# A change to a kernel

A Trainium2 kernel in raw Bass. Each change is traced through the code before it is run; then its result is given, and at the end why.

## The inputs

From the reference program:

~~~python
kernel_name = 'mk_gnn_preln_d2_gnn_r8_6b074a'
~~~

The reference program's inputs, by name, type and shape:

~~~text
x: float32 [1250, 512]
src: int32 [21250]
dst: int32 [21250]
edge_attr_128: float32 [21250, 128]
L0_gnn_Wl0: float32 [512, 512]
L0_gnn_bl0: float32 [512]
L0_gnn_Wr0: float32 [512, 512]
L0_gnn_Wl1: float32 [512, 512]
L0_gnn_bl1: float32 [512]
L0_gnn_Wr1: float32 [512, 512]
L1_gnn_W1: float32 [512, 640]
L1_gnn_b1: float32 [512]
L1_gnn_W2: float32 [512, 512]
L1_gnn_b2: float32 [512]
L1_gnn_W_ih: float32 [1536, 512]
L1_gnn_W_hh: float32 [1536, 512]
L1_gnn_b_ih: float32 [1536]
L1_gnn_b_hh: float32 [1536]
L1_gnn_gamma: float32 [512]
L1_gnn_beta: float32 [512]
L1_gnn_run_mean: float32 [512]
L1_gnn_run_var: float32 [512]
~~~

## The kernel

This version passes the check below. Parts that the changes do not touch are left out, as marked.

~~~python
import concourse.bass as bass
from concourse import mybir
from contextlib import ExitStack
P = 128
N = 1250
D = 512
ED = 128
E = 21250
NT = -(-N // P)
NP = NT * P
LAST = N - (NT - 1) * P
KC = D // P
ET = -(-E // P)
FULL = E // P
TAIL = E - FULL * P
U = 3
TC = 172
ROWS2 = ET - P
EPS = 1e-5
NG = 14
GT = 12
GP = GT // 2
NPAIR = (ET - 1) // 2
PAIRS_OF = [min(GP, NPAIR - g * GP) for g in range(NG)]
BASE_MAX = NP - P
NW = 10
GB = 5
EB = 4
MB = 3
JOBS = []
# ... lines 31 to 56 left out
JOB = {name: i for i, name in enumerate(JOBS)}
LN_CHUNKS = [(0, NT), (0, NT - 2), (NT - 2, NT)]
STAGED = ["Wl0", "Wr0", "Wl1", "Wr1", "W1a", "W2", "ih_r", "hh_r", "ih_n", "hh_n", "ih_z", "hh_z"]
LAST_JOB = {w: JOB[(w, KC - 1)] for w in STAGED}
LAST_JOB["W1a"] = JOB[("W1b", 0)]
SLOT = {"Wl0": "A", "Wr0": "B", "Wl1": "A", "Wr1": "B", "W1a": "A", "W1b": "E", "W2": "B", "ih_r": "A",
        "hh_r": "C", "ih_n": "B", "hh_n": "A", "ih_z": "C", "hh_z": "B"}
def build_gnn(nc, x, src, dst, edge_attr, Wl0, bl0, Wr0, Wl1, bl1, Wr1, W1, b1, W2, b2, W_ih, W_hh,
              b_ih, b_hh, gamma, beta, run_mean, run_var, out, p_table, h_stash, xh_stash):
    f32, f32r, f16, i32 = mybir.dt.float32, mybir.dt.float32r, mybir.dt.float16, mybir.dt.int32
    ALU, ACT, AX = mybir.AluOpType, mybir.ActivationFunctionType, mybir.AxisListType
# ... lines 68 to 71 left out
    with ExitStack() as ctx:
        KB = 1024
        top = [nc.sbuf_base + (-nc.sbuf_base) % 32]
        def region(nbytes):
            at = top[0]
            top[0] += nbytes
            assert top[0] <= nc.sbuf_usable_end, (top[0], nc.sbuf_usable_end)
            return at
        class Part:
            def __init__(self, start, nbytes):
                self.at, self.end = start, start + nbytes
            def __call__(self, name, shape, dt):
                size = mybir.dt.size(dt)
                for s in shape[1:]:
                    size *= s
                size += (-size) % 32
                t = nc.alloc_sbuf_tensor_at(name, shape, dt, offset=self.at)
                self.at += size
                assert self.at <= self.end, (name, self.at - self.end)
                return t
        def part(nbytes):
            return Part(region(nbytes), nbytes)
        misc = part(13 * KB + KB // 4)
        ident = misc("ident", [P, P], f32)
        iota = misc("iota", [P, P], f32)
# ... lines 97 to 115 left out
        base_b = misc("base_b", [P, NG], f32)
        dstR = misc("dstR", [P, NG * GT], f32)
        dstX = misc("dstX", [P, ET], f32)
        window = misc("window", [P, NW], f32)
        tab2 = misc("tab2", [1, 32], i32)
        sums = misc("sums", [P, 3, NT], f32)
        feat = part(40 * KB)
        feat_at = feat.at
# ... lines 124 to 134 left out
        AT = sage("AT", [P, NT, NP], f32)
# ... lines 136 to 156 left out
        gline = rows("gline", [P, 4], f32)
        gkey = rows("gkey", [P, NG * GT], f32)
        last_base = rows("last_base", [P, 1], f32)
# ... lines 160 to 166 left out
        line_i = rows("line_i", [1, 2, 32], i32)
        def inside(at, nbytes):
            return Part(big + int(at * KB), int(nbytes * KB))
        before = inside(0, 20)
        h2 = before("h2", [P, NT, D], f32)
        in_m = inside(0, 24)
        m = [in_m(f"m{j}", [P, 2 * D], f32) for j in range(MB)]
        Racc = inside(24, 22)("Racc", [P, KC, NP], f32)
        edge = inside(46, 24)
        ea = [edge(f"ea{j}", [P, 2, ED], f32) for j in range(EB)]
        eaT_hi = [edge(f"eaT_hi{j}", [P, 2 * P], f32r) for j in range(MB)]
        eaT_lo = [edge(f"eaT_lo{j}", [P, 2 * P], f32r) for j in range(MB)]
        hot = [edge(f"hot{j}", [P, 2 * P], f32) for j in range(MB)]
        Rtmp = [edge(f"Rtmp{j}", [P, D], f32) for j in range(2)]
        ones_f = edge("ones_f", [P, P], f32)
        diag = [edge(f"diag{j}", [P, P], f32) for j in range(2)]
        zeros = edge("zeros", [P, D], f16)
        RT_lo = inside(0, 20)("RT_lo", [P, KC, NP], f32r)
        RT_hi = inside(46, 20)("RT_hi", [P, KC, NP], f32r)
        in_ta = inside(20, 4)
# ... lines 187 to 194 left out
        u_lo = Part(x_at, 20 * KB)("u_lo", [P, NT, D], f32r)
        rn = Part(x_at, 20 * KB)("rn", [P, NT, D], f32)
        in_xs = Part(x_at, 20 * KB)
        gathered = [in_xs(f"gathered{j}", [P, 2 * D], f32) for j in range(GB)]
        tmps = part(12 * KB)
        tmp_at = tmps.at
        va = [tmps(f"va{j}", [P, D], f32) for j in range(2)]
# ... lines 202 to 219 left out
        ps = ctx.enter_context(nc.psum_tensor("ps", [P, 8 * D], f32))
        bank = [ps[:, b * D:(b + 1) * D] for b in range(8)]
# ... lines 222 to 224 left out
        names = """idx_zero idx_loaded x_loaded const ends_made tables ends_bcast tile_tables
            reach_made reach_T tab_ready tab2_ready hot_ready hot_used counts_done counts_out ln_stats ln_sqrt ln_ready
            h_made staged tr_pe tr_hi tr_lo u_done u_out sv_done z_made g_made x1_made
            h2_made p_done p_made xh_made h_stored xh_stored bias_loaded bias_sqrt
            u_lo u_whole sums_made
            ea_T ea_hi ea_lo q_done q_used m_made hot_made summed racc_zero
            R_out R_T R_added RT_hi RT_lo diag_made cntb_done cntb_out agg_done agg_f agg_hi agg_lo
            x_ea x_idx x_gathered x_T x_hi x_lo x_q x_add x_m x_hot x_summed x_R_out x_R_T x_R_added
            r_done r_sum r_made n_done n_hn n_mul n_bias n_sum n_made z_done z_sum z_gate z_diff z_mul
            z_base z_out dve_chain pool_chain gate gate_bias n_bias_loaded""".split()
        S = {n: ctx.enter_context(nc.semaphore("s_" + n)) for n in names}
        x_again = [ctx.enter_context(nc.semaphore(f"s_x_again{j}")) for j in range(2)]
        p_stored = [ctx.enter_context(nc.semaphore(f"s_p_stored{j}")) for j in range(2)]
        ea_loaded = [ctx.enter_context(nc.semaphore(f"s_ea_loaded{j}")) for j in range(EB)]
        p_gathered = [ctx.enter_context(nc.semaphore(f"s_p_gathered{j}")) for j in range(GB)]
        h_loaded = [ctx.enter_context(nc.semaphore(f"s_h_loaded{j}")) for j in range(2)]
        xh_loaded = [ctx.enter_context(nc.semaphore(f"s_xh_loaded{j}")) for j in range(2)]
        out_stored = [ctx.enter_context(nc.semaphore(f"s_out_stored{j}")) for j in range(2)]
        block = ctx.enter_context(nc.Block())
        class Visits:
            def __init__(self, eng):
                self.eng, self.base, self.at = eng, [], []
            def load(self, c):
                if not self.at:
                    self.at.append(self.eng.value_load(tab[0:1, 16:17], min_val=1, max_val=700))
                while len(self.base) <= c:
                    k = len(self.base)
                    self.base.append(self.eng.value_load(tab[0:1, k:k + 1], min_val=-U * 700, max_val=ET))
                    self.at.append(self.eng.value_load(tab[0:1, 17 + k:18 + k], min_val=2, max_val=700))
            def of(self, c):
                self.load(c)
                return self.base[c], self.at[c], self.at[c + 1]
        def first_tile(eng, v, base):
            return nc.s_assert_within(eng.snap(v * U + base), 0, TC - U,
                                      skip_runtime_bounds_check_because="the tile tables bound the visits")
        class Rest:
            def __init__(self, eng):
                self.eng = eng
                eng.wait_ge(S["tab2_ready"], 1)
                self.windows = eng.value_load(tab2[0:1, 0:1], min_val=1, max_val=NW)
                self.tiles = eng.value_load(tab2[0:1, 1:2], min_val=1, max_val=ET)
            def tile(self, i):
                return nc.s_assert_within(self.eng.snap(i * -1 + (ET - 1)), 0, ET - 1,
                                          skip_runtime_bounds_check_because="the loop counts the tiles")
        XE, XM, XG, XT = NPAIR % EB, NPAIR % MB, NPAIR % GB, NPAIR % 2
        XQ = psQ[XT][:, 0:D]
        XR = psQ[XT][:, D:2 * D]
        @block.sync
        def _(sp):
# ... lines 274 to 284 left out
            def stage_weights(w):
                if STAGED.index(w):
                    sp.wait_ge(S["tr_pe"], LAST_JOB[STAGED[STAGED.index(w) - 1]] + 1)
                rows_of = weight_rows[w]
                sp.dma_start(stage[:, :, 0:rows_of.shape[1]], rows_of.rearrange("(b p) k -> p b k", p=P))\
                  .then_inc(S["staged"], 16)
# ... lines 291 to 318 left out
            with sp.Fori(0, rest.windows) as w:
                with sp.Fori(0, rest.tiles) as i:
                    t = rest.tile(i)
# ... lines 322 to 349 left out
        def _(pool):
            chain = [0]
            def link(ins):
                chain[0] += 1
                ins.then_inc(S["pool_chain"], 1)
                pool.wait_ge(S["pool_chain"], chain[0])
# ... lines 356 to 381 left out
                pool.wait_ge(S["h2_made"], n + 1)
                pool.wait_ge(S["x1_made"], n + 1)
                pool.tensor_tensor(xt[:, n, :], x1[:, n, :], h2[:, n, :], ALU.add).then_inc(S["xh_made"], 1)
            pool.memset(zeros[:, :], 0.0)
            pool.memset(Racc[:, :, :], 0.0).then_inc(S["racc_zero"], 1)
            pool.wait_ge(S["xh_stored"], 16 * NT)
            pool.wait_ge(p_stored[0], 16 * (NT // 2))
            pool.wait_ge(p_stored[1], 16 * (NT // 2))
            for n in range(NPAIR):
                b = n % GB
                if n >= GB:
                    pool.wait_ge(S["m_made"], n - GB + 1)
                for j in range(2):
                    pool.indirect_dma_start(
# ... lines 396 to 398 left out
            rest = Rest(pool)
            pool.wait_ge(S["m_made"], NPAIR - GB + 1)
            with pool.Fori(0, rest.windows) as w:
                with pool.Fori(0, rest.tiles) as i:
                    v = w * ET + i
                    pool.wait_ge(S["x_summed"], v + 1)
                    pool.sem_inc(S["gate"], 1)
                    t = rest.tile(i)
                    pool.tensor_copy(idx[:, :], srcI[:, bass.ds(t, 1)]).then_inc(S["x_idx"], 1)
# ... lines 408 to 429 left out
        def _(act):
# ... lines 431 to 435 left out
            def ln_root(k):
                act.wait_ge(S["ln_stats"], k + 1)
                a, b = LN_CHUNKS[k]
                act.activation(ln[:, 1, a:b], ln[:, 0, a:b], ACT.Sqrt).then_inc(S["ln_sqrt"], 1)
            def hi_part(name, k):
                j = JOB[(name, k)]
                act.wait_ge(S["tr_pe"], j + 1)
                if name in ("h", "g", "h2"):
                    o = hT_hi[:, k, :]
                elif name == "W1b":
                    o = W1b_hi[:, :]
                else:
                    o = slot[SLOT[name]][0][:, k, :]
                i = psT[j % 2][:, :]
                act.activation(o, i, ACT.Copy).then_inc(S["tr_hi"], 1)
# ... lines 451 to 464 left out
            def make_h(c):
                if c < 2:
                    act.wait_ge(S["ln_ready"], 1)
                else:
                    act.wait_ge(S["tr_pe"], JOB[("h", c - 2)] + 1)
                act.activation(ht[c % 2][:, :], xt[:, c, :], ACT.Relu, bias=shift[:, c:c + 1],
                               scale=rstd[:, c:c + 1]).then_inc(S["h_made"], 1)
# ... lines 472 to 493 left out
            def u_out(layer, n):
                act.wait_ge(S["u_done"], layer * NT + n + 1)
                act.activation(u_hi[:, n, :], bank[n % 2], ACT.Copy).then_inc(S["u_out"], 1)
# ... lines 497 to 516 left out
            def reload_x(n):
                act.dma_start(ht[n % 2][0:P if n < NT - 1 else LAST, :], x[n * P:min((n + 1) * P, N), :])\
                   .then_inc(x_again[n % 2], 16)
# ... lines 520 to 532 left out
            def make_h2(n):
                act.activation(h2[:, n, :], x1[:, n, :], ACT.Relu, bias=shift[:, n:n + 1],
                               scale=rstd[:, n:n + 1]).then_inc(S["h2_made"], 1)
            def store_p(n):
                act.wait_ge(S["p_made"], n + 1)
                act.dma_start(p_table[n * P:(n + 1) * P, :], va[n % 2][:, :]).then_inc(p_stored[n % 2], 16)
            act.wait_ge(S["tab2_ready"], 1)
            def hi_of_edges(n):
                act.wait_ge(S["ea_T"], n + 1)
                if n >= MB:
                    act.wait_ge(S["q_done"], n - MB + 1)
                act.activation(eaT_hi[n % MB][:, :], psT[n % 2][:, 0:2 * P], ACT.Copy).then_inc(S["ea_hi"], 1)
            def relu_messages(n):
                act.wait_ge(S["q_used"], n + 1)
                if n >= MB:
                    act.wait_ge(S["summed"], n - MB + 1)
                act.activation(m[n % MB][:, :], gathered[n % GB][:, :], ACT.Relu).then_inc(S["m_made"], 1)
            def take_window(g):
                act.wait_ge(S["summed"], min(GP * (g + 1), NPAIR))
                if g >= 2:
                    act.wait_ge(S["R_T"], g - 1)
                act.activation(Rtmp[g % 2][:, :], bank[4], ACT.Copy).then_inc(S["R_out"], 1)
            make_h2(0)
            make_h2(1)
            for n in range(NT):
# ... lines 558 to 577 left out
            hi_of_edges(2)
            act.wait_ge(S["h_stored"], 16 * NT)
            for n in range(NPAIR):
                if n >= GP + 2 and (n - 2) % GP == 0:
                    take_window((n - 2) // GP - 1)
                if n + 3 < NPAIR:
                    hi_of_edges(n + 3)
                relu_messages(n)
            rest = Rest(act)
            act.wait_ge(S["q_done"], NPAIR - MB + 1)
            act.wait_ge(S["summed"], NPAIR - MB + 1)
            act.wait_ge(S["R_T"], NG - 1)
            with act.Fori(0, rest.windows) as w:
                with act.Fori(0, rest.tiles) as i:
                    v = w * ET + i
                    act.wait_ge(S["x_T"], v + 2)
                    act.activation(eaT_hi[XM][:, 0:P], psT[XT][:, 0:P], ACT.Copy).then_inc(S["x_hi"], 1)
                    act.wait_ge(S["x_add"], v + 1)
                    act.activation(m[XM][:, 0:D], gathered[XG][:, 0:D], ACT.Relu).then_inc(S["x_m"], 1)
                    act.wait_ge(S["x_summed"], v + 2)
                    act.activation(Rtmp[XT - 1][:, :], XR, ACT.Copy).then_inc(S["x_R_out"], 1)
            take_window(NG - 1)
            act.wait_ge(S["R_added"], NG)
            for i in range(6):
                nb, half = i // 2, i % 2
                w = min(D, NP - nb * D)
                act.activation(RT_hi[:, 2 * half:2 * half + 2, nb * D:nb * D + w],
                               Racc[:, 2 * half:2 * half + 2, nb * D:nb * D + w], ACT.Copy).then_inc(S["RT_hi"], 1)
            for i in range(3 * KC):
                nb, oc = i // KC, i % KC
                act.wait_ge(S["agg_f"], i + 1)
                act.wait_ge(S["agg_done"], KC * (nb + 1))
                w = min(D, NP - nb * D)
                act.activation(RT_hi[:, oc, nb * D:nb * D + w], ta[i % 2][:, 0:w], ACT.Copy).then_inc(S["agg_hi"], 1)
                if i == 3:
                    act.wait_ge(S["RT_lo"], 6)
                    for k in range(KC):
                        hi_part("hh_r", k)
# ... lines 616 to 637 left out
        def _(dve):
            chain = [0]
            def link(ins):
                chain[0] += 1
                ins.then_inc(S["dve_chain"], 1)
                dve.wait_ge(S["dve_chain"], chain[0])
# ... lines 644 to 693 left out
            dve.scalar_tensor_tensor(tab[0:1, 0:NT], line[0:1, 4, 15:15 + NT], -float(U), line[0:1, 0, 0:NT],
                                     ALU.mult, ALU.add).then_inc(S["tab_ready"], 1)
            link(dve.tensor_scalar(base_b[:, :], gends[:, 0, :], float(BASE_MAX), None, ALU.min))
            link(dve.tensor_tensor(gends[:, 2, :], gends[:, 1, :], base_b[:, :], ALU.subtract))
            link(dve.tensor_reduce(gline[:, 0:1], gends[:, 2, :], AX.X, ALU.max))
            link(dve.tensor_scalar(gline[:, 1:2], gline[:, 0:1], float(P - 1), None, ALU.is_le))
            dve.tensor_scalar(tab2[0:1, 0:1], gline[0:1, 1:2], float(1 - NW), float(NW), ALU.mult, ALU.add)
            dve.tensor_scalar(tab2[0:1, 1:2], gline[0:1, 1:2], float(1 - ET), float(ET), ALU.mult, ALU.add)
            dve.tensor_copy(tab2[0:1, 2:2 + NG], base_b[0:1, :])
            link(dve.tensor_tensor(last_base[:, :], base_b[:, NG - 1:NG], gline[:, 1:2], ALU.mult))
            dve.wait_ge(S["const"], 2)
            dve.tensor_copy(tab2[0:1, 16:16 + NW], window[0:1, :])
            link(dve.tensor_tensor(gkey[:, :].rearrange("p (g t) -> p g t", t=GT),
                                   dstF[:, 0:NG * GT].rearrange("p (g t) -> p g t", t=GT),
                                   base_b[:, :].unsqueeze(2).to_broadcast([P, NG, GT]), ALU.subtract))
            dve.tensor_copy(tab2[0:1, 16:17], last_base[0:1, :])
            dve.tensor_scalar(dstX[:, :], dstF[:, 0:ET], last_base[:, 0:1], None, ALU.subtract)
            link(dve.tensor_scalar(dstR[:, :], gkey[:, :], 1.0, gline[:, 1:2], ALU.add, ALU.mult))
            dve.tensor_scalar(dstR[:, :], dstR[:, :], 1.0, None, ALU.subtract).then_inc(S["tab2_ready"], 1)
            def ln_begin(k):
                a, b = LN_CHUNKS[k]
                dve.tensor_scalar(ln[:, 0, a:b], mv[:, a:b, 1], EPS, None, ALU.add).then_inc(S["ln_stats"], 1)
            def ln_finish(k):
                a, b = LN_CHUNKS[k]
                dve.wait_ge(S["ln_sqrt"], k + 1)
                link(dve.reciprocal(ln[:, 2, a:b], ln[:, 1, a:b]))
                link(dve.tensor_tensor(ln[:, 3, a:b], ln[:, 2, a:b], ln[:, 2, a:b], ALU.mult))
                link(dve.tensor_tensor(ln[:, 4, a:b], ln[:, 3, a:b], ln[:, 0, a:b], ALU.mult))
                link(dve.tensor_scalar(ln[:, 5, a:b], ln[:, 4, a:b], -0.5, 1.5, ALU.mult, ALU.add))
                link(dve.tensor_tensor(rstd[:, a:b], ln[:, 5, a:b], ln[:, 2, a:b], ALU.mult))
                dve.scalar_tensor_tensor(shift[:, a:b], mv[:, a:b, 0], -1.0, rstd[:, a:b], ALU.mult, ALU.mult)\
                   .then_inc(S["ln_ready"], 1)
            def lo_part(name, k):
                j = JOB[(name, k)]
                dve.wait_ge(S["tr_hi"], j + 1)
                if name in ("h", "g", "h2"):
                    hi, lo = (t[:, k, :] for t in (hT_hi, hT_lo))
                elif name == "W1b":
                    hi, lo = W1b_hi[:, :], W1b_lo[:, :]
                else:
                    hi, lo = (t[:, k, :] for t in slot[SLOT[name]])
                i = psT[j % 2][:, :]
                dve.tensor_tensor(lo, i, hi.bitcast(f32), ALU.subtract).then_inc(S["tr_lo"], 1)
# ... lines 737 to 765 left out
            def u_whole(layer):
                dve.wait_ge(S["u_lo"], (layer + 1) * NT)
                with dve.If(exact > 0):
                    for n in range(NT):
                        dve.tensor_tensor(u_all[:, n, :], u_hi[:, n, :].bitcast(f32), u_lo[:, n, :].bitcast(f32),
                                          ALU.add)
                dve.drain().then_inc(S["u_whole"], 1)
            def u_lo_of(layer, n):
                dve.wait_ge(S["u_out"], layer * NT + n + 1)
                dve.tensor_tensor(u_lo[:, n, :], bank[n % 2], u_hi[:, n, :].bitcast(f32), ALU.subtract)\
                   .then_inc(S["u_lo"], 1)
# ... lines 777 to 795 left out
            def sage_sum(layer, n):
                dve.wait_ge(S["sv_done"], layer * NT + n + 1)
                if layer == 0 and n >= 2:
                    dve.wait_ge(S["g_made"], n - 1)
                link(dve.tensor_tensor(va[n % 2][:, :], bank[4 + n % 2], (bl0_b, bl1_b)[layer][:, :], ALU.add))
                dve.scalar_tensor_tensor(za[n % 2][:, :], bank[2 + n % 2], rcnt[:, n:n + 1], va[n % 2][:, :],
                                         ALU.mult, ALU.add).then_inc(S["z_made"], 1)
# ... lines 803 to 814 left out
            def stats(n):
                dve.wait_ge(S["x1_made"], n + 1)
                link(dve.bn_stats(bn6[:, n, :], x1[:, n, :]))
                return dve.bn_aggr(mv[:, n, :], bn6[:, n, :])
# ... lines 819 to 835 left out
            def lo_of_edges(n):
                dve.wait_ge(S["ea_hi"], n + 1)
                if n >= MB:
                    dve.wait_ge(S["q_done"], n - MB + 1)
                dve.tensor_tensor(eaT_lo[n % MB][:, :], psT[n % 2][:, 0:2 * P], eaT_hi[n % MB][:, :].bitcast(f32),
                                  ALU.subtract).then_inc(S["ea_lo"], 1)
            def add_gathered(n):
                dve.wait_ge(S["q_done"], n + 1)
                dve.wait_ge(p_gathered[n % GB], 32 * (n // GB + 1))
                dve.tensor_tensor(gathered[n % GB][:, :], psQ[n % 2], gathered[n % GB][:, :], ALU.add)\
                   .then_inc(S["q_used"], 1)
            def one_hot(n):
                if n >= MB:
                    dve.wait_ge(S["summed"], n - MB + 1)
                for j in range(2):
                    last = dve.tensor_scalar(hot[n % MB][:, j * P:(j + 1) * P], iota[:, :],
                                             dstR[:, 2 * n + j:2 * n + j + 1], None, ALU.is_equal)
                last.then_inc(S["hot_made"], 1)
            def add_window(g):
                base = dve.value_load(tab2[0:1, 2 + g:3 + g], min_val=0, max_val=BASE_MAX)
                dve.wait_ge(S["R_T"], g + 1)
                if g:
                    dve.wait_ge(S["R_added"], g)
                else:
                    dve.wait_ge(S["racc_zero"], 1)
                o = Racc[:, :, bass.ds(base, P)]
                dve.tensor_tensor(o, bank[5].rearrange("p (k n) -> p k n", k=KC), o, ALU.add).then_inc(S["R_added"], 1)
            def diagonal(c):
                if c >= 2:
                    dve.wait_ge(S["cntb_done"], c - 1)
                dve.tensor_scalar(diag[c % 2][:, :], ident[:, :], cnt[:, c:c + 1], None, ALU.mult)\
                   .then_inc(S["diag_made"], 1)
            def cntb_copy(q):
                w = min(D, NP - q * D)
                dve.wait_ge(S["cntb_done"], min(NT, KC * (q + 1)))
                dve.tensor_copy(cntb[:, q * D:q * D + w], bank[(3, 4, 2)[q]][:, 0:w]).then_inc(S["cntb_out"], 1)
            lo_part("h2", 0)
            lo_part("h2", 1)
            dve.memset(ones_f[:, :], 1.0).then_inc(S["diag_made"], 1)
            diagonal(0)
            link(stats(NT - 1))
# ... lines 877 to 899 left out
            lo_of_edges(0)
            lo_of_edges(1)
            lo_of_edges(2)
            for n in range(NPAIR):
                add_gathered(n)
                one_hot(n)
                if n + 3 < NPAIR:
                    lo_of_edges(n + 3)
                if n >= GP + 2 and (n - 2) % GP == 0:
                    add_window((n - 2) // GP - 1)
            rest = Rest(dve)
            dve.wait_ge(S["q_done"], NPAIR - MB + 1)
            dve.wait_ge(S["R_added"], NG - 1)
            dve.wait_ge(S["summed"], NPAIR - MB + 1)
            with dve.Fori(0, rest.windows) as w:
                at = dve.value_load(tab2[0:1, bass.ds(dve.snap(w + 16), 1)], min_val=0, max_val=BASE_MAX)
                with dve.Fori(0, rest.tiles) as i:
                    v = w * ET + i
                    t = rest.tile(i)
                    dve.tensor_scalar(hot[XM][:, 0:P], iota[:, :], window[:, bass.ds(w, 1)], dstX[:, bass.ds(t, 1)],
                                      ALU.add, ALU.is_equal).then_inc(S["x_hot"], 1)
                    dve.wait_ge(S["x_hi"], v + 1)
                    dve.tensor_tensor(eaT_lo[XM][:, 0:P], psT[XT][:, 0:P], eaT_hi[XM][:, 0:P].bitcast(f32),
                                      ALU.subtract).then_inc(S["x_lo"], 1)
                    dve.wait_ge(S["x_q"], v + 1)
                    dve.wait_ge(S["x_gathered"], v * 16 + 16)
                    dve.tensor_tensor(gathered[XG][:, 0:D], XQ, gathered[XG][:, 0:D], ALU.add).then_inc(S["x_add"], 1)
                    dve.wait_ge(S["x_R_T"], v + 1)
                    o = Racc[:, :, bass.ds(at, P)]
                    dve.tensor_tensor(o, XR.rearrange("p (k n) -> p k n", k=KC), o, ALU.add)\
                       .then_inc(S["x_R_added"], 1)
                    dve.wait_ge(S["x_R_added"], v + 2)
            add_window(NG - 1)
            for i in range(6):
                nb, half = i // 2, i % 2
                w = min(D, NP - nb * D)
                dve.wait_ge(S["RT_hi"], i + 1)
                dve.tensor_tensor(RT_lo[:, 2 * half:2 * half + 2, nb * D:nb * D + w],
                                  Racc[:, 2 * half:2 * half + 2, nb * D:nb * D + w],
                                  RT_hi[:, 2 * half:2 * half + 2, nb * D:nb * D + w].bitcast(f32), ALU.subtract)\
                   .then_inc(S["RT_lo"], 1)
            def agg_lo(i):
                nb, oc = i // KC, i % KC
                w = min(D, NP - nb * D)
                dve.wait_ge(S["agg_hi"], i + 1)
                dve.tensor_tensor(RT_lo[:, oc, nb * D:nb * D + w], ta[i % 2][:, 0:w],
                                  RT_hi[:, oc, nb * D:nb * D + w].bitcast(f32), ALU.subtract)\
                   .then_inc(S["agg_lo"], 1)
# ... lines 948 to 971 left out
            def n_sum(n):
                dve.wait_ge(S["n_bias"], n + 1)
                if n >= 2:
                    dve.wait_ge(S["n_made"], n - 1)
                dve.tensor_tensor(te[n % 2][:, :], bank[2 + n % 2], ta[n % 2][:, :], ALU.add).then_inc(S["n_sum"], 1)
# ... lines 977 to 1012 left out
        def _(pe):
# ... lines 1014 to 1045 left out
            def product(o, lhs, rhs, start=True, stop=True):
                for kc in range(KC):
                    for p, (a, b) in enumerate(((0, 0), (0, 1), (1, 0))):
                        last = pe.matmul(o, lhs[a](kc), rhs[b](kc), start=start and kc == 0 and p == 0,
                                         stop=stop and kc == KC - 1 and p == 2)
                return last
            def nodes(t, n):
                if t is RT:
                    return tuple((lambda kc, y=y: y[:, kc, n * P:(n + 1) * P]) for y in t)
                return tuple((lambda kc, y=y: y[:, n, kc * P:(kc + 1) * P]) for y in t)
            def weights(name):
                return tuple((lambda kc, y=y: y[:, kc, :]) for y in slot[SLOT[name]])
# ... lines 1058 to 1064 left out
            for c in range(NT):
                if c >= 2:
                    pe.wait_ge(S["counts_out"], c - 1)
                A = psA[c % 2]
# ... lines 1069 to 1087 left out
            def product_u(layer, n):
                i = layer * NT + n
                if i >= 2:
                    pe.wait_ge(S["u_lo"], i - 1)
                pe.wait_ge(S["tr_lo"], JOB[(("h", "g")[layer], n)] + 1)
                product(bank[n % 2], nodes(hT, n), weights(f"Wl{layer}")).then_inc(S["u_done"], 1)
# ... lines 1094 to 1142 left out
            def transpose_edges(n):
                b = n % EB
                pe.wait_ge(ea_loaded[b], 16 * (n // EB + 1))
                if n >= 2:
                    pe.wait_ge(S["ea_lo"], n - 1)
                for j in range(2):
                    last = pe.transpose(psT[n % 2][:, j * P:(j + 1) * P], ea[b][:, j, :], ident[:, :])
                last.then_inc(S["ea_T"], 1)
            def multiply_edges(n):
                hi, lo = eaT_hi[n % MB], eaT_lo[n % MB]
                pe.wait_ge(S["ea_lo"], n + 1)
                if n >= 2:
                    pe.wait_ge(S["q_used"], n - 1)
                for j in range(2):
                    o, e = psQ[n % 2][:, j * D:(j + 1) * D], slice(j * P, (j + 1) * P)
                    pe.matmul(o, hi[:, e], W1b_hi[:, :], start=True, stop=False)
                    pe.matmul(o, hi[:, e], W1b_lo[:, :], start=False, stop=False)
                    last = pe.matmul(o, lo[:, e], W1b_hi[:, :], start=False, stop=True)
                last.then_inc(S["q_done"], 1)
            def sum_messages(n):
                g, i = n // GP, n % GP
                pe.wait_ge(S["m_made"], n + 1)
                pe.wait_ge(S["hot_made"], n + 1)
                if i == 0 and g:
                    pe.wait_ge(S["R_out"], g)
                for j in range(2):
                    last = pe.matmul(bank[4], hot[n % MB][:, j * P:(j + 1) * P], m[n % MB][:, j * D:(j + 1) * D],
                                     start=i == 0 and j == 0, stop=i == PAIRS_OF[g] - 1 and j == 1)
                last.then_inc(S["summed"], 1)
            def turn_window(g):
                pe.wait_ge(S["R_out"], g + 1)
                if g:
                    pe.wait_ge(S["R_added"], g)
                for b in range(KC):
                    last = pe.transpose(bank[5][:, b * P:(b + 1) * P], Rtmp[g % 2][:, b * P:(b + 1) * P], ident[:, :])
                last.then_inc(S["R_T"], 1)
            pe.sem_inc(S["x_T"], 1)
            pe.sem_inc(S["x_summed"], 1)
            pe.sem_inc(S["x_R_added"], 1)
            def job_h2(n):
                pe.wait_ge(S["h2_made"], n + 1)
                job("h2", n)
            job_h2(0)
            for n in range(NT):
# ... lines 1187 to 1193 left out
                product(bank[n % 2], nodes(hT, n), weights("W1a")).then_inc(S["p_done"], 1)
                pe.wait_ge(S["diag_made"], n + 2)
                pe.matmul(bank[(3, 4, 2)[n // KC]][:, (n % KC) * P:(n % KC + 1) * P], ones_f[:, :],
                          diag[n % 2][:, :], start=True, stop=True).then_inc(S["cntb_done"], 1)
            for k in range(KC):
                job("ih_r", k)
# ... lines 1200 to 1202 left out
            pe.wait_ge(S["p_made"], NT)
            pe.wait_ge(S["cntb_out"], 3)
            multiply_edges(0)
            transpose_edges(2)
            for n in range(NPAIR):
                if n + 3 < NPAIR:
                    transpose_edges(n + 3)
                if n + 1 < NPAIR:
                    multiply_edges(n + 1)
                if n >= GP + 2 and (n - 2) % GP == 0:
                    turn_window((n - 2) // GP - 1)
                if n >= 2:
                    sum_messages(n - 2)
            rest = Rest(pe)
            pe.wait_ge(S["ea_lo"], NPAIR - 1)
            pe.wait_ge(S["q_used"], NPAIR - 1)
            with pe.Fori(0, rest.windows) as w:
                with pe.Fori(0, rest.tiles) as i:
                    v = w * ET + i
                    pe.wait_ge(S["x_ea"], v * 16 + 16)
                    pe.transpose(psT[XT][:, 0:P], ea[XE][:, 0, :], ident[:, :]).then_inc(S["x_T"], 1)
                    pe.wait_ge(S["x_lo"], v + 1)
                    pe.matmul(XQ, eaT_hi[XM][:, 0:P], W1b_hi[:, :], start=True, stop=False)
                    pe.matmul(XQ, eaT_hi[XM][:, 0:P], W1b_lo[:, :], start=False, stop=False)
                    pe.matmul(XQ, eaT_lo[XM][:, 0:P], W1b_hi[:, :], start=False, stop=True).then_inc(S["x_q"], 1)
                    pe.wait_ge(S["x_m"], v + 1)
                    pe.wait_ge(S["x_hot"], v + 1)
                    pe.wait_ge(S["x_R_added"], v + 1)
                    pe.matmul(XR, hot[XM][:, 0:P], m[XM][:, 0:D], start=True, stop=True).then_inc(S["x_summed"], 1)
                    pe.wait_ge(S["x_R_out"], v + 1)
                    for b in range(KC):
                        last = pe.transpose(XR[:, b * P:(b + 1) * P], Rtmp[XT - 1][:, b * P:(b + 1) * P], ident[:, :])
                    last.then_inc(S["x_R_T"], 1)
            sum_messages(NPAIR - 2)
            sum_messages(NPAIR - 1)
            turn_window(NG - 1)
            w2 = slot[SLOT["W2"]]
            for i in range(3 * KC):
                nb, oc = i // KC, i % KC
                w = min(D, NP - nb * D)
                if oc == 0:
                    pe.wait_ge(S["RT_lo"], 2 * (nb + 1))
                if i >= 6:
                    pe.wait_ge(S["agg_f"], i - 5)
                product(bank[i % 6][:, 0:w], tuple((lambda kc, y=y: y[:, kc, oc * P:(oc + 1) * P]) for y in w2),
                        tuple((lambda kc, y=y: y[:, kc, nb * D:nb * D + w]) for y in RT)).then_inc(S["agg_done"], 1)
                if 4 <= i < 4 + KC:
                    job("hh_r", i - 4)
            def r_state(n):
                if n >= 2:
                    pe.wait_ge(S["r_sum"], n - 1)
                product(bank[n % 2], nodes(hT, n), weights("hh_r"), stop=False)
            pe.wait_ge(S["tr_lo"], LAST_JOB["hh_r"] + 1)
            pe.wait_ge(S["agg_f"], 8)
            r_state(0)
            r_state(1)
# ... lines 1259 to 1266 left out
            def n_input(n):
                if n >= 2:
                    pe.wait_ge(S["n_sum"], n - 1)
                product(bank[2 + n % 2], nodes(RT, n), weights("ih_n"))
# ... lines 1271 to 1281 left out
            def z_input(n):
                if n >= 2:
                    pe.wait_ge(S["z_sum"], n - 1)
                product(bank[n % 2], nodes(RT, n), weights("ih_z"), stop=False)
# ... lines 1286 to 1295 left out
_INS = ['x', 'src', 'dst', 'edge_attr_128', 'L0_gnn_Wl0', 'L0_gnn_bl0', 'L0_gnn_Wr0', 'L0_gnn_Wl1', 'L0_gnn_bl1',
        'L0_gnn_Wr1', 'L1_gnn_W1', 'L1_gnn_b1', 'L1_gnn_W2', 'L1_gnn_b2', 'L1_gnn_W_ih', 'L1_gnn_W_hh',
        'L1_gnn_b_ih', 'L1_gnn_b_hh', 'L1_gnn_gamma', 'L1_gnn_beta', 'L1_gnn_run_mean', 'L1_gnn_run_var']
def kernel(**inputs):
# ... lines 1300 to 1305 left out
    for name in _INS:
        a = _np.ascontiguousarray(inputs[name])
        arrays[f"in_{name}"] = a
        args.append(nc.dram_tensor(f"in_{name}", a.shape, _mybir.dt.from_np(a.dtype), kind="ExternalInput").ap())
    f32 = _mybir.dt.float32
    args.append(nc.dram_tensor("out_0", (N, D), f32, kind="ExternalOutput").ap())
    args.append(nc.dram_tensor("p_table", (NP, D), f32, kind="Internal").ap())
    args.append(nc.dram_tensor("h_stash", (P, NT, D), f32, kind="Internal").ap())
    args.append(nc.dram_tensor("xh_stash", (P, NT, D), f32, kind="Internal").ap())
# ... lines 1315 to 1318 left out
~~~

## The check

Each version is built for the chip and then run in the instruction-level simulator with its race detector on. The run must end, and the outputs must be finite and agree with the reference within bounds. A version can fail by a data race, a semaphore race, a deadlock, NaN or inf, wrong values, a read of memory that it has not written, or a refusal by the build. The simulator fills memory that was never written with NaN and refuses most reads of bytes that still belong to an earlier tile.

## Change 1, to the kernel above

~~~diff
--- before.py
+++ after.py
@@ -17,14 +17,15 @@
 TC = 172
 ROWS2 = ET - P
 EPS = 1e-5
-NG = 14
-GT = 12
+GT = 6
+NG = -(-ET // GT)
 GP = GT // 2
+W = 64
 NPAIR = (ET - 1) // 2
 PAIRS_OF = [min(GP, NPAIR - g * GP) for g in range(NG)]
-BASE_MAX = NP - P
+BASE_MAX = NP - W
 NW = 10
-GB = 5
+GB = 6
 EB = 4
 MB = 3
 JOBS = []
@@ -117,7 +118,7 @@
         dstR = misc("dstR", [P, NG * GT], f32)
         dstX = misc("dstX", [P, ET], f32)
         window = misc("window", [P, NW], f32)
-        tab2 = misc("tab2", [1, 32], i32)
+        tab2 = misc("tab2", [1, 48], i32)
         sums = misc("sums", [P, 3, NT], f32)
         feat = part(40 * KB)
         feat_at = feat.at
@@ -171,16 +172,16 @@
         h2 = before("h2", [P, NT, D], f32)
         in_m = inside(0, 24)
         m = [in_m(f"m{j}", [P, 2 * D], f32) for j in range(MB)]
+        gathered = [in_m("gathered0", [P, 2 * D], f32)]
         Racc = inside(24, 22)("Racc", [P, KC, NP], f32)
         edge = inside(46, 24)
         ea = [edge(f"ea{j}", [P, 2, ED], f32) for j in range(EB)]
         eaT_hi = [edge(f"eaT_hi{j}", [P, 2 * P], f32r) for j in range(MB)]
         eaT_lo = [edge(f"eaT_lo{j}", [P, 2 * P], f32r) for j in range(MB)]
-        hot = [edge(f"hot{j}", [P, 2 * P], f32) for j in range(MB)]
-        Rtmp = [edge(f"Rtmp{j}", [P, D], f32) for j in range(2)]
+        hot = [edge(f"hot{j}", [P, GT * W], f32) for j in range(2)]
+        x_hot = edge("x_hot", [P, P], f32)
         ones_f = edge("ones_f", [P, P], f32)
         diag = [edge(f"diag{j}", [P, P], f32) for j in range(2)]
-        zeros = edge("zeros", [P, D], f16)
         RT_lo = inside(0, 20)("RT_lo", [P, KC, NP], f32r)
         RT_hi = inside(46, 20)("RT_hi", [P, KC, NP], f32r)
         in_ta = inside(20, 4)
@@ -195,7 +196,7 @@
         u_lo = Part(x_at, 20 * KB)("u_lo", [P, NT, D], f32r)
         rn = Part(x_at, 20 * KB)("rn", [P, NT, D], f32)
         in_xs = Part(x_at, 20 * KB)
-        gathered = [in_xs(f"gathered{j}", [P, 2 * D], f32) for j in range(GB)]
+        gathered += [in_xs(f"gathered{j}", [P, 2 * D], f32) for j in range(1, GB)]
         tmps = part(12 * KB)
         tmp_at = tmps.at
         va = [tmps(f"va{j}", [P, D], f32) for j in range(2)]
@@ -228,8 +229,8 @@
             h2_made p_done p_made xh_made h_stored xh_stored bias_loaded bias_sqrt
             u_lo u_whole sums_made
             ea_T ea_hi ea_lo q_done q_used m_made hot_made summed racc_zero
-            R_out R_T R_added RT_hi RT_lo diag_made cntb_done cntb_out agg_done agg_f agg_hi agg_lo
-            x_ea x_idx x_gathered x_T x_hi x_lo x_q x_add x_m x_hot x_summed x_R_out x_R_T x_R_added
+            R_added RT_hi RT_lo diag_made cntb_done cntb_out agg_done agg_f agg_hi agg_lo
+            x_ea x_idx x_gathered x_T x_hi x_lo x_q x_add x_m x_hot x_summed x_R_added
             r_done r_sum r_made n_done n_hn n_mul n_bias n_sum n_made z_done z_sum z_gate z_diff z_mul
             z_base z_out dve_chain pool_chain gate gate_bias n_bias_loaded""".split()
         S = {n: ctx.enter_context(nc.semaphore("s_" + n)) for n in names}
@@ -382,7 +383,6 @@
                 pool.wait_ge(S["h2_made"], n + 1)
                 pool.wait_ge(S["x1_made"], n + 1)
                 pool.tensor_tensor(xt[:, n, :], x1[:, n, :], h2[:, n, :], ALU.add).then_inc(S["xh_made"], 1)
-            pool.memset(zeros[:, :], 0.0)
             pool.memset(Racc[:, :, :], 0.0).then_inc(S["racc_zero"], 1)
             pool.wait_ge(S["xh_stored"], 16 * NT)
             pool.wait_ge(p_stored[0], 16 * (NT // 2))
@@ -547,11 +547,6 @@
                 if n >= MB:
                     act.wait_ge(S["summed"], n - MB + 1)
                 act.activation(m[n % MB][:, :], gathered[n % GB][:, :], ACT.Relu).then_inc(S["m_made"], 1)
-            def take_window(g):
-                act.wait_ge(S["summed"], min(GP * (g + 1), NPAIR))
-                if g >= 2:
-                    act.wait_ge(S["R_T"], g - 1)
-                act.activation(Rtmp[g % 2][:, :], bank[4], ACT.Copy).then_inc(S["R_out"], 1)
             make_h2(0)
             make_h2(1)
             for n in range(NT):
@@ -578,15 +573,12 @@
             hi_of_edges(2)
             act.wait_ge(S["h_stored"], 16 * NT)
             for n in range(NPAIR):
-                if n >= GP + 2 and (n - 2) % GP == 0:
-                    take_window((n - 2) // GP - 1)
                 if n + 3 < NPAIR:
                     hi_of_edges(n + 3)
                 relu_messages(n)
             rest = Rest(act)
             act.wait_ge(S["q_done"], NPAIR - MB + 1)
             act.wait_ge(S["summed"], NPAIR - MB + 1)
-            act.wait_ge(S["R_T"], NG - 1)
             with act.Fori(0, rest.windows) as w:
                 with act.Fori(0, rest.tiles) as i:
                     v = w * ET + i
@@ -594,9 +586,6 @@
                     act.activation(eaT_hi[XM][:, 0:P], psT[XT][:, 0:P], ACT.Copy).then_inc(S["x_hi"], 1)
                     act.wait_ge(S["x_add"], v + 1)
                     act.activation(m[XM][:, 0:D], gathered[XG][:, 0:D], ACT.Relu).then_inc(S["x_m"], 1)
-                    act.wait_ge(S["x_summed"], v + 2)
-                    act.activation(Rtmp[XT - 1][:, :], XR, ACT.Copy).then_inc(S["x_R_out"], 1)
-            take_window(NG - 1)
             act.wait_ge(S["R_added"], NG)
             for i in range(6):
                 nb, half = i // 2, i % 2
@@ -696,17 +685,17 @@
             link(dve.tensor_scalar(base_b[:, :], gends[:, 0, :], float(BASE_MAX), None, ALU.min))
             link(dve.tensor_tensor(gends[:, 2, :], gends[:, 1, :], base_b[:, :], ALU.subtract))
             link(dve.tensor_reduce(gline[:, 0:1], gends[:, 2, :], AX.X, ALU.max))
-            link(dve.tensor_scalar(gline[:, 1:2], gline[:, 0:1], float(P - 1), None, ALU.is_le))
+            link(dve.tensor_scalar(gline[:, 1:2], gline[:, 0:1], float(W - 1), None, ALU.is_le))
             dve.tensor_scalar(tab2[0:1, 0:1], gline[0:1, 1:2], float(1 - NW), float(NW), ALU.mult, ALU.add)
             dve.tensor_scalar(tab2[0:1, 1:2], gline[0:1, 1:2], float(1 - ET), float(ET), ALU.mult, ALU.add)
             dve.tensor_copy(tab2[0:1, 2:2 + NG], base_b[0:1, :])
-            link(dve.tensor_tensor(last_base[:, :], base_b[:, NG - 1:NG], gline[:, 1:2], ALU.mult))
+            link(dve.tensor_scalar(last_base[:, :], base_b[:, NG - 1:NG], float(NP - P), gline[:, 1:2], ALU.min, ALU.mult))
             dve.wait_ge(S["const"], 2)
-            dve.tensor_copy(tab2[0:1, 16:16 + NW], window[0:1, :])
+            dve.tensor_copy(tab2[0:1, 32:32 + NW], window[0:1, :])
             link(dve.tensor_tensor(gkey[:, :].rearrange("p (g t) -> p g t", t=GT),
                                    dstF[:, 0:NG * GT].rearrange("p (g t) -> p g t", t=GT),
                                    base_b[:, :].unsqueeze(2).to_broadcast([P, NG, GT]), ALU.subtract))
-            dve.tensor_copy(tab2[0:1, 16:17], last_base[0:1, :])
+            dve.tensor_copy(tab2[0:1, 32:33], last_base[0:1, :])
             dve.tensor_scalar(dstX[:, :], dstF[:, 0:ET], last_base[:, 0:1], None, ALU.subtract)
             link(dve.tensor_scalar(dstR[:, :], gkey[:, :], 1.0, gline[:, 1:2], ALU.add, ALU.mult))
             dve.tensor_scalar(dstR[:, :], dstR[:, :], 1.0, None, ALU.subtract).then_inc(S["tab2_ready"], 1)
@@ -844,22 +833,24 @@
                 dve.wait_ge(p_gathered[n % GB], 32 * (n // GB + 1))
                 dve.tensor_tensor(gathered[n % GB][:, :], psQ[n % 2], gathered[n % GB][:, :], ALU.add)\
                    .then_inc(S["q_used"], 1)
-            def one_hot(n):
-                if n >= MB:
-                    dve.wait_ge(S["summed"], n - MB + 1)
-                for j in range(2):
-                    last = dve.tensor_scalar(hot[n % MB][:, j * P:(j + 1) * P], iota[:, :],
-                                             dstR[:, 2 * n + j:2 * n + j + 1], None, ALU.is_equal)
-                last.then_inc(S["hot_made"], 1)
+            def one_hots(g):
+                if g >= 2:
+                    dve.wait_ge(S["summed"], GP * (g - 1))
+                t = 2 * PAIRS_OF[g]
+                dve.tensor_tensor(hot[g % 2][:, 0:t * W].rearrange("p (t n) -> p t n", t=t),
+                                  iota[:, 0:W].unsqueeze(1).to_broadcast([P, t, W]),
+                                  dstR[:, g * GT:g * GT + t].unsqueeze(2).to_broadcast([P, t, W]),
+                                  ALU.is_equal).then_inc(S["hot_made"], 1)
             def add_window(g):
                 base = dve.value_load(tab2[0:1, 2 + g:3 + g], min_val=0, max_val=BASE_MAX)
-                dve.wait_ge(S["R_T"], g + 1)
+                dve.wait_ge(S["summed"], min(GP * (g + 1), NPAIR))
                 if g:
                     dve.wait_ge(S["R_added"], g)
                 else:
                     dve.wait_ge(S["racc_zero"], 1)
-                o = Racc[:, :, bass.ds(base, P)]
-                dve.tensor_tensor(o, bank[5].rearrange("p (k n) -> p k n", k=KC), o, ALU.add).then_inc(S["R_added"], 1)
+                o = Racc[:, :, bass.ds(base, W)]
+                dve.tensor_tensor(o, bank[4 + g % 2][:, 0:KC * W].rearrange("p (k n) -> p k n", k=KC), o, ALU.add)\
+                   .then_inc(S["R_added"], 1)
             def diagonal(c):
                 if c >= 2:
                     dve.wait_ge(S["cntb_done"], c - 1)
@@ -900,23 +891,26 @@
             lo_of_edges(0)
             lo_of_edges(1)
             lo_of_edges(2)
+            one_hots(0)
             for n in range(NPAIR):
                 add_gathered(n)
-                one_hot(n)
+                if n % GP == 1 and n // GP + 1 < NG:
+                    one_hots(n // GP + 1)
                 if n + 3 < NPAIR:
                     lo_of_edges(n + 3)
-                if n >= GP + 2 and (n - 2) % GP == 0:
-                    add_window((n - 2) // GP - 1)
+                if n >= GP and n % GP == GP - 1:
+                    add_window(n // GP - 1)
+            add_window(NG - 2)
             rest = Rest(dve)
             dve.wait_ge(S["q_done"], NPAIR - MB + 1)
             dve.wait_ge(S["R_added"], NG - 1)
             dve.wait_ge(S["summed"], NPAIR - MB + 1)
             with dve.Fori(0, rest.windows) as w:
-                at = dve.value_load(tab2[0:1, bass.ds(dve.snap(w + 16), 1)], min_val=0, max_val=BASE_MAX)
+                at = dve.value_load(tab2[0:1, bass.ds(dve.snap(w + 32), 1)], min_val=0, max_val=NP - P)
                 with dve.Fori(0, rest.tiles) as i:
                     v = w * ET + i
                     t = rest.tile(i)
-                    dve.tensor_scalar(hot[XM][:, 0:P], iota[:, :], window[:, bass.ds(w, 1)], dstX[:, bass.ds(t, 1)],
+                    dve.tensor_scalar(x_hot[:, :], iota[:, :], window[:, bass.ds(w, 1)], dstX[:, bass.ds(t, 1)],
                                       ALU.add, ALU.is_equal).then_inc(S["x_hot"], 1)
                     dve.wait_ge(S["x_hi"], v + 1)
                     dve.tensor_tensor(eaT_lo[XM][:, 0:P], psT[XT][:, 0:P], eaT_hi[XM][:, 0:P].bitcast(f32),
@@ -924,7 +918,7 @@
                     dve.wait_ge(S["x_q"], v + 1)
                     dve.wait_ge(S["x_gathered"], v * 16 + 16)
                     dve.tensor_tensor(gathered[XG][:, 0:D], XQ, gathered[XG][:, 0:D], ALU.add).then_inc(S["x_add"], 1)
-                    dve.wait_ge(S["x_R_T"], v + 1)
+                    dve.wait_ge(S["x_summed"], v + 2)
                     o = Racc[:, :, bass.ds(at, P)]
                     dve.tensor_tensor(o, XR.rearrange("p (k n) -> p k n", k=KC), o, ALU.add)\
                        .then_inc(S["x_R_added"], 1)
@@ -1162,20 +1156,18 @@
             def sum_messages(n):
                 g, i = n // GP, n % GP
                 pe.wait_ge(S["m_made"], n + 1)
-                pe.wait_ge(S["hot_made"], n + 1)
-                if i == 0 and g:
-                    pe.wait_ge(S["R_out"], g)
+                if i == 0:
+                    pe.wait_ge(S["hot_made"], g + 1)
+                    if g >= 2:
+                        pe.wait_ge(S["R_added"], g - 1)
                 for j in range(2):
-                    last = pe.matmul(bank[4], hot[n % MB][:, j * P:(j + 1) * P], m[n % MB][:, j * D:(j + 1) * D],
-                                     start=i == 0 and j == 0, stop=i == PAIRS_OF[g] - 1 and j == 1)
+                    h = hot[g % 2][:, (2 * i + j) * W:(2 * i + j + 1) * W]
+                    for b in range(KC):
+                        last = pe.matmul(bank[4 + g % 2][:, b * W:(b + 1) * W],
+                                         m[n % MB][:, j * D + b * P:j * D + (b + 1) * P], h,
+                                         start=i == 0 and j == 0 and b == 0,
+                                         stop=i == PAIRS_OF[g] - 1 and j == 1 and b == KC - 1)
                 last.then_inc(S["summed"], 1)
-            def turn_window(g):
-                pe.wait_ge(S["R_out"], g + 1)
-                if g:
-                    pe.wait_ge(S["R_added"], g)
-                for b in range(KC):
-                    last = pe.transpose(bank[5][:, b * P:(b + 1) * P], Rtmp[g % 2][:, b * P:(b + 1) * P], ident[:, :])
-                last.then_inc(S["R_T"], 1)
             pe.sem_inc(S["x_T"], 1)
             pe.sem_inc(S["x_summed"], 1)
             pe.sem_inc(S["x_R_added"], 1)
@@ -1209,10 +1201,8 @@
                     transpose_edges(n + 3)
                 if n + 1 < NPAIR:
                     multiply_edges(n + 1)
-                if n >= GP + 2 and (n - 2) % GP == 0:
-                    turn_window((n - 2) // GP - 1)
-                if n >= 2:
-                    sum_messages(n - 2)
+                if n >= 1:
+                    sum_messages(n - 1)
             rest = Rest(pe)
             pe.wait_ge(S["ea_lo"], NPAIR - 1)
             pe.wait_ge(S["q_used"], NPAIR - 1)
@@ -1228,14 +1218,11 @@
                     pe.wait_ge(S["x_m"], v + 1)
                     pe.wait_ge(S["x_hot"], v + 1)
                     pe.wait_ge(S["x_R_added"], v + 1)
-                    pe.matmul(XR, hot[XM][:, 0:P], m[XM][:, 0:D], start=True, stop=True).then_inc(S["x_summed"], 1)
-                    pe.wait_ge(S["x_R_out"], v + 1)
                     for b in range(KC):
-                        last = pe.transpose(XR[:, b * P:(b + 1) * P], Rtmp[XT - 1][:, b * P:(b + 1) * P], ident[:, :])
-                    last.then_inc(S["x_R_T"], 1)
-            sum_messages(NPAIR - 2)
+                        last = pe.matmul(XR[:, b * P:(b + 1) * P], m[XM][:, b * P:(b + 1) * P], x_hot[:, :],
+                                         start=b == 0, stop=b == KC - 1)
+                    last.then_inc(S["x_summed"], 1)
             sum_messages(NPAIR - 1)
-            turn_window(NG - 1)
             w2 = slot[SLOT["W2"]]
             for i in range(3 * KC):
                 nb, oc = i // KC, i % KC
~~~

### Trace

1. The hunks in order.
- Constants: GT=6, NG=28, GP=3, W=64, BASE_MAX=1216, GB=6.
- `tab2` becomes 48 wide.
- `gathered0` moves into `in_m`. `hot` becomes two group buffers, `x_hot` is new, and `Rtmp` and `zeros` go. `gathered1..5` lie at `x_at`.
- Semaphores R_out, R_T, x_R_out and x_R_T go.
- Pool: the memset of `zeros` goes.
- Act: `take_window` and the XR copy go.
- DVE tables: threshold W-1, `last_base` capped, window table moved to column 32.
- DVE: `one_hots(g)`; `add_window` reads bank 4+g%2; loop placement changes; the rest loop uses `x_hot` and x_summed.
- PE: `sum_messages` yields transposed sums directly; `turn_window` goes; the rest loop does likewise.

2. Counts. ET=167 and NPAIR=83. NG*GT=168, the same width as 14*12, so `dstR`, `gkey` and the `dstF[:, 0:NG * GT]` slice keep their shapes. `PAIRS_OF[27]`=min(3, 83-81)=2. Tile 166 stays for the rest loop. `tab2` holds 0, 1, 2..29 and 32..41, with no overlap in 48 columns. Growth of `base_b` and `tab2` is 64 bytes each after padding; the part total cannot be formed. `gends` is built in left-out lines.

3. Values of the rest tile. `last_base` is min(base, 1152) times the flag. With base above 1152, dst minus 1152 is at most 127, so a 128-wide `x_hot` still reaches it. `max_val=NP - P` matches. In the fallback, the flag is 0, `dstR` becomes -1 and matches no iota value, so the group windows add zero.

4. Group matmul. `lhsT` is m, 128 edges by 128 features; `rhs` is 128 edges by 64 nodes. The output is 128 features by 64 nodes at columns b*64, which is the layout `add_window` reads as `"p (k n) -> p k n"`. Does one start flag serve four column blocks? The Trainium skill's PSUM page says a first matmul clears the whole bank's bits on the quadrants written, and later matmuls overwrite where the bit is clear. Block 0 clears the bank over 128 partitions; blocks 1 to 3 with j=0 overwrite, and then all add. XR uses the same idiom. The values hold.

5. Bank turnover. `sum_messages(3g)` waits `R_added` g-1, so windows 0..g-2 are out before bank 4+g%2 is restarted. DVE reads one bank while PE fills the other. `cntb_out` 3 precedes the phase and frees bank 4. No collision appears.

6. Could DVE and PE block each other? `one_hots(n // GP + 1)` at n=1 makes group 1 without waiting. At n=4 it makes group 2 and waits summed 3, which needs `sum_messages(2)` in PE trip 3. That trip needs `multiply_edges(4)` with q_used 3 and ea_lo 5; `lo_of_edges(4)` is in DVE trip 1. All are available before DVE trip 4. At n=5 `add_window(0)` waits summed 3. `sum_messages(6)` needs R_added 1 and hot_made 3, issued at DVE n=5 and n=4.
Middle trip n=40: `one_hots(14)` waits summed 39, supplied by `sum_messages(38)` in PE trip 39. At n=79, `one_hots(27)` waits 78. At n=80, `add_window(25)`; after the loop, `add_window(26)` waits summed 81, given by PE trip 81. PE trip 82 runs `sum_messages(81)` on R_added 26 and hot_made 28, both already issued. `sum_messages(82)` and `add_window(27)` close after the rest loop with summed 83. No cycle.

7. Rest loop. XM=2, XG=5, XE=3, XT=1. m[2] was last used by pair 80, covered by summed 81. gathered[5] was last used by pair 77, covered by m_made 78. XR in psQ[1] is covered by q_used 82. x_summed starts at 1, so `x_summed >= v+2` means this trip's sum, and it replaces x_R_T correctly. `x_hot` is rewritten only after DVE has passed that wait. The removed act waits guarded only Rtmp and XR reads that no longer exist.

8. Operands. `one_hots` takes two SBUF inputs at partition 0 with zero free-dimension steps, and writes SBUF. `add_window` has one PSUM input. Edge space: 4+3+3+3+0.5+0.5+1 = 15 KiB of 24. `ones_f` moves to a lower offset, and is written after `lo_part("h2", 0)`, which follows a PE job issued behind the layer-1 matmuls; MATMULs complete in order. Twenty-eight static `value_load`s replace fourteen on DVE; register handling is not printed.

9. Where does `gathered0` lie? `in_m` starts at big+0; three m buffers take 0..12 KiB, so `gathered0` takes 12..16 KiB. `h2 = before("h2", [P, NT, D], f32)` takes 0..20 KiB, 2 KiB per tile, so `gathered0` covers h2 tiles 6 and 7. Formerly all gather buffers were at `x_at`, away from h2.

10. Are all readers of h2 tiles 6 and 7 done when gather 0 is issued? The pool waits only `xh_stored` and `p_stored[0]`, `p_stored[1]`; for n<GB there is no m_made wait.
- Pool's own `xt = x1 + h2` add feeds xh_made and then the xh store: covered by xh_stored.
- PE's `job_h2` transposes: every P tile is stored, so p_done and hence the transposes are past.
- A third reader is implied by act. Before the first `relu_messages` act runs `act.wait_ge(S["h_stored"], 16 * NT)`. What act overwrites from there is m, laid over h2, so this is the guard for the store of h2 to `h_stash`. The store's own line is left out.

11. Does anything carry h_stored to the pool? Act's wait stands after the loop that issues the P stores, so p_stored does not carry that wait itself. xh_stored counts a different store. If both stores are on one queue, that gives no help: the skill's DMA page says two DMAs through the same engine are not ordered in completion and only the full semaphore shows it. Later gathers into slot 0, from n=6, wait m_made and inherit act's wait; the first, n=0, does not. So the write of `gathered0` by gather 0 and the store's read of h2 tiles 6 and 7 appear unordered in the printed lines. A left-out pool wait, or a sync wait on h_stored before the xh stores, would alter this.

12. End of phase. RT_lo over 0..20 KiB overlaps `gathered0`, but DVE has summed 83 by `add_window(27)`, which implies every relu read it. That place holds.

13. Weighing: schedule, banks and arithmetic hold. The relocated `gathered0` over h2 has no printed wait for h_stored, while the adjacent m buffers do. The forecast is a data race between the first gather and the h store; the doubt lies in the left-out store lines.

Verdict before the run: it fails with a data race (chance of passing: 35 in 100).

### Result

The version passed the check. It also gave the right result on a Trainium2 chip.

## Why change 1 passed

A near version deadlocked:

~~~text
DeadlockException: Deadlock detected!
simulate(): machine quiescent with 12 timeline(s) still parked — deadlock:
  Core 0: DVE waits for an instruction of its own.
  The program has branches, so an instruction said to be still to come may never run.
  Core 0: DVE is stuck at I-4871 (EventSemaphore, just after kernel.py:266): s_R_added (Sem150) is 26 and must be >= 27. DVE I-4949 (TensorTensor, kernel.py:852) would add 1, but comes 28 instructions after this wait, on the same engine.
[cut]
~~~

From that version to this one:

~~~diff
--- before.py
+++ after.py
@@ -901,4 +901,5 @@
                 if n >= GP and n % GP == GP - 1:
                     add_window(n // GP - 1)
+            add_window(NG - 2)
             rest = Rest(dve)
             dve.wait_ge(S["q_done"], NPAIR - MB + 1)
~~~

The place most likely to break was the hand-over from the unrolled windows to the rest loop. DVE calls `add_window(n // GP - 1)` only where `n % GP == GP - 1` and `n >= GP`. With GP=3 and NPAIR=83 that means n=5, 8, ..., 80: 26 calls, windows 0 to 25. A little after the loop DVE reaches `dve.wait_ge(S["R_added"], NG - 1)`, which needs 27.

In this version `add_window(NG - 2)` stands before that wait and supplies the 27th increment. Its own wait is for summed 81, which `sum_messages(80)` gives in PE trip 81; nothing there depends on the rest loop.

The near version lacked exactly that line. Its message says DVE is stuck with `s_R_added` at 26, needing 27, while I-4949 would add 1 but comes 28 instructions later on the same engine. By the diff's line numbers, line 852 is the add in `add_window`, and the only such call left after the wait is `add_window(NG - 1)`, after the rest loop.

The rule comes from the code and the message: DVE cannot pass a wait whose missing increment comes only from its own later instruction. The new bank, start flag and rest-loop orders of steps 4, 5 and 7 also hold on recount. The kernel passed the simulator and, separately, gave the right result on the chip.

The trace in hindsight. Steps 10 and 11 went wrong. They took `pool.wait_ge(S["xh_stored"], 16 * NT)` and the two p_stored waits as all the pool waits before gather 0, and assumed that h_stored guards a read of h2 still open at that point. The printed lines show neither the source nor the waits of that store. They supported an open question, not a race, and step 13 should not have ranked it as the forecast. The passing version has the same `gathered0` placement, and no race was reported; which line orders it is not shown. Step 11 also misapplied the DMA page: within one queue of one engine, when a later descriptor completes, an earlier one has finished reading, though not writing. The hazard here is the store's read of h2, so an h store queued ahead of the P stores on the same engines could be covered by p_stored.

Step 6 reached the deciding line, placing `add_window(26)` after the loop, but never set it against `dve.wait_ge(S["R_added"], NG - 1)`. Counting 26 calls in the loop against the 27 needed would have shown why the extra call is required and sufficient. Step 7 listed the rest loop's entry conditions and left that one out. It also said that the removed act waits guarded only Rtmp and XR reads; the wait on x_summed also kept act's next write of `m[XM]` behind the matmul that reads it, but act's own x_T wait in the next trip gives that order before and after the change, since PE issues that trip's transpose behind the matmul, and so do DVE's x_summed wait and its next x_add. The other numbers in the trace recount correctly.

To carry over. When a change shifts the loop positions at which an engine makes its increments, count those issued before each fixed-count wait on that same engine. A missing wait inferred only from unprinted lines should stay an open question.
